# A change to a kernel

A Trainium2 kernel in raw Bass. Each change is traced through the code before it is run; then its result is given, and at the end why.

## The inputs

From the reference program:

~~~python
kernel_name = 'mk_gps_d1_gnn_r8_e2f42a'
~~~

The reference program's inputs, by name, type and shape:

~~~text
x: float32 [6250, 256]
src: int32 [200000]
dst: int32 [200000]
L0_gnn_W0: float32 [256, 256]
L0_gnn_b0: float32 [256]
L0_gnn_g0: float32 [256]
L0_gnn_beta0: float32 [256]
L0_gnn_W1: float32 [256, 256]
L0_gnn_b1: float32 [256]
L0_gnn_g1: float32 [256]
L0_gnn_beta1: float32 [256]
L0_mix_w_qkv: float32 [1536, 256]
L0_mix_w_out: float32 [256, 512]
L0_mix_b_out: float32 [256]
L0_ffn_Wr: float32 [256, 8]
L0_ffn_br: float32 [8]
L0_ffn_W1: float32 [8, 256, 512]
L0_ffn_b1: float32 [8, 512]
L0_ffn_W2: float32 [8, 512, 256]
L0_ffn_b2: float32 [8, 256]
L0_ffn_gamma: float32 [256]
L0_ffn_beta: float32 [256]
~~~

## The kernel

This version passes the check below. Parts that the changes do not touch are left out, as marked.

~~~python
from contextlib import ExitStack
import concourse.bass as bass
from concourse import mybir
F32 = mybir.dt.float32
F16 = mybir.dt.float16
BF16 = mybir.dt.bfloat16
I32 = mybir.dt.int32
U16 = mybir.dt.uint16
ALU = mybir.AluOpType
ACT = mybir.ActivationFunctionType
AX = mybir.AxisListType
P = 128
N = 6250
E = 200000
D = 256
DC = D // P
NT = 50
# ... lines 18 to 20 left out
NP = NT // 2
# ... lines 22 to 25 left out
NE, F = 8, 512
FJ = 2 * F // P
EPS = 1e-5
X_SCALE = 2048.0
CAP = float(-(-N * 5 // (4 * NE)))
LG_W = 11
W = 1 << LG_W
# ... lines 33 to 45 left out
HALF = NT // 2
# ... lines 47 to 70 left out
def loaded(nc, ap, engine, most):
    return nc.values_load_multi_w_load_instructions(
        ap, engines=(engine,), min_val=1, max_val=most,
# ... lines 74 to 80 stand in the diff
PIECE_AT = {PB[q] // 4 - (31 if q < len(PB) - 2 else 88): q for q in range(1, len(PB) - 1)}
# ... lines 82 to 100 left out
        self.eng, self.sem, self.n, self.at = eng, sem, 0, 0
    def link(self, ins):
        ins.then_inc(self.sem, 1)
        self.n += 1
        self.eng.wait_ge(self.sem, self.at + self.n)
        if not isinstance(self.at, int):
            self.eng.nop(nofuse=True)
# ... lines 108 to 130 left out
def gps_layer(nc, x, src, dst, w0, b0, g0, be0, w1, b1, g1, be1, wq, wkv, wo, bo,
              wr, br, fw1, fb1, fw2, fb2, ga, be, out):
    ctx = ExitStack()
    with ctx:
        def sb(name, shape, dt=F32):
            return ctx.enter_context(nc.sbuf_tensor(name, shape, dt))
        def sem(name):
            return ctx.enter_context(nc.semaphore(name))
# ... lines 139 to 146 left out
        xn = sb("xn", [P, NT * D])
        tabs = sb("tabs", [P, NT * XW // 2])
        ringf = sb("ring", [P, NT * P])
        big = sb("big", [P, 4096])
        xT = [sb(f"xT{b}", [P, 2 * D]) for b in range(2)]
# ... lines 152 to 158 left out
        uinv = sb("uinv", [P, NT])
        small = sb("small", [P, 320])
        msc = sb("mix_small", [P, 320])
        ident = sb("ident", [P, P])
        ones = sb("ones", [P, P])
        ones_b = sb("ones_b", [P, P], BF16)
        valid = sb("valid", [P, 1])
        eps_c = sb("eps_c", [P, 1])
        scale_c = sb("scale_c", [P, 2])
        unscale_c = sb("unscale_c", [P, 2])
# ... lines 169 to 172 left out
        fsc = sb("product_scales", [P, 16])
        zsc = sb("z_scales", [P, 2])
# ... lines 175 to 222 left out
        wq_s = tabs[:, 4096:5120]
# ... lines 224 to 230 stand in the diff
        fw_part = [outer[:, 6656 + n * 2048:6656 + (n + 1) * 2048] for n in range(3)]
        fw_max = small[:, 286:294]
        g_s = big[:, 0:512]
        gw = [big[:, 512:1024], big[:, 1024:1536]]
# ... lines 235 to 240 left out
        hp = ringf[:, 0:2048].bitcast(F16).rearrange("p (s h c) -> p s h c", s=4, h=2)
# ... lines 242 to 249 stand in the diff
        slab = [ringf[:, n * 1600:(n + 1) * 1600].bitcast(F16).rearrange("p (c r) -> p c r", r=P) for n in range(4)]
        slab_a = [outer[:, n * 1600:(n + 1) * 1600].bitcast(F16).rearrange("p (c r) -> p c r", r=P) for n in range(4)]
# ... lines 252 to 255 left out
        ps = ctx.enter_context(nc.psum_tensor("banks", [P, 4096], F32))
        bank = [ps[:, n * 512:(n + 1) * 512] for n in range(8)]
# ... lines 258 to 276 left out
        def two(ap):
            return ap.rearrange("p (t d) -> p t d", t=2)
        def both(ap):
            return ap.unsqueeze(1).to_broadcast([P, 2, D])
        def tile(buf, t, n=1):
            return buf[:, bass.ds(t * D, n * D)]
        s_edges, s_w, s_wmix = sem("edges_in"), sem("weights_in"), sem("mix_weights_in")
# ... lines 284 to 300 left out
        s_sc = sem("table_scales")
        s_sq1, s_rs1, s_nmr, s_nrm = sem("ln1_var"), sem("ln1_std"), sem("ln1_scale"), sem("ln1_done")
        s_hi = sem("table1_high")
        s_lo = [sem("table0_low"), sem("table1_low")]
        s_tab = [sem("table0_written"), sem("table1_written")]
        s_hrow = [sem("heavy_rows0"), sem("heavy_rows1")]
        s_wc = sem("kv_weights_centred")
        s_mtp, s_mxT, s_kvp, s_kvc, s_kvq, s_kvr, s_kvs, s_kn, s_dots = (
            sem("mix_transposed"), sem("mix_xT"), sem("kv_product"), sem("kv_copied"), sem("kv_squares"),
            sem("kv_var"), sem("kv_std"), sem("k_scaled"), sem("dots_added"))
        s_dd, s_mp, s_mc, s_gp, s_gc = (sem("dots_diag"), sem("m_product"), sem("m_copied"),
# ... lines 312 to 314 left out
        s_slab = [[sem(f"slab{l}_slot{n}_in") for n in range(4)] for l in range(2)]
# ... lines 316 to 326 stand in the diff
        s_gb = [sem(f"h{l}_affine") for l in range(2)]
# ... lines 328 to 333 left out
        s_wmax, s_wred, s_rowmax, s_scrow, s_scall = ([sem(f"weights{n}_in") for n in range(3)], sem("weights_reduced"), sem("maxima_in_rows"),
# ... lines 335 to 356 left out
        def _(sp):
            sp.dma_start(e_src, src).then_inc(s_edges, 16)
            sp.dma_start(e_dst, dst).then_inc(s_edges, 16)
            for n in range(5):
                w = NT // 5 * P
# ... lines 362 to 371 stand in the diff
            sp.dma_start(borow, bo).then_inc(s_w, 16)
            sp.dma_start(wr_s[:, :].rearrange("p (c e) -> p c e", c=DC), wr.rearrange("(c p) e -> p c e", p=P)).then_inc(s_w, 16)
            sp.dma_start(br_s[:, :], br).then_inc(s_w, 16)
            sp.wait_ge(s_zt, 1)
            sp.dma_start(rests.rearrange("(b p) c -> p b c", p=P), zero_t.unsqueeze(1).to_broadcast([P, RB, P])).then_inc(s_zeroed, 16)
# ... lines 377 to 510 left out
        def _(pool):
# ... lines 512 to 549 left out
            def affine(l, p):
                pool.wait_ge(s_nr[l], p + 1)
                pool.nop(nofuse=True)
                pool.tensor_tensor(two(tile(xn, p * 2, 2)), two(tile(xn, p * 2, 2)), both(gvec[l][1]),
                                   op=ALU.add).then_inc(s_gb[l], 1)
            def heavy_rows(l):
# ... lines 556 to 563 stand in the diff
                pool.wait_ge(s_xf, p + 1)
                pool.nop(nofuse=True)
                if isinstance(p, int) and p == 0:
                    pool.tensor_copy(mean_acc, tile(xn, 0, 2)).then_inc(s_macc, 1)
# ... lines 568 to 590 left out
        def _(act):
            act.wait_ge(s_const, CONSTS)
            def norm(t):
                act.activation(tile(xn, t), tile(xs, t), ACT.Identity, bias=nmr[:, t:t + 1], scale=rstd[:, t:t + 1]).then_inc(s_nrm, 1)
            def mix_xT(t):
                act.wait_ge(s_mtp, t + 1)
                if t >= 2:
# ... lines 598 to 603 stand in the diff
# ... lines 604 to 624 left out
            def window(w):
# ... lines 626 to 629 left out
# ... lines 630 to 635 stand in the diff
# ... lines 636 to 639 left out
            act.activation(rstd[:, :], var_all, ACT.Sqrt, bias=eps_c[:, :]).then_inc(s_rs1, 1)
# ... lines 641 to 685 left out
# ... lines 686 to 703 stand in the diff
                act.activation(std_of(n, b), var_of(n, b), ACT.Sqrt, bias=eps_c[:, :]).then_inc(s_std[n], 1)
            def silu(l, p):
                act.wait_ge(s_gb[l], p + 1)
                act.nop(nofuse=True)
                act.activation(tile(xn, p * 2, 2), tile(xn, p * 2, 2), ACT.Silu).then_inc(s_y[l], 1)
            def xfT(p):
                act.wait_ge(s_ft, p + 1)
                act.activation(xfp[:, p * 2:p * 2 + 2, 0:D], two(bank[XF_BANKS[p % 3]]), ACT.Copy, scale=X_SCALE).then_inc(s_fc, 1)
# ... lines 712 to 719 stand in the diff
# ... lines 720 to 723 left out
# ... lines 724 to 734 stand in the diff
# ... lines 735 to 737 left out
                    for n in range(*XF_LOWS[3]):
# ... lines 739 to 746 stand in the diff
# ... lines 747 to 794 left out
        def _(pe):
            mm = pe.matmul
            PARTS = ((0, 0), (0, 1), (1, 0))
            pe.wait_ge(s_const, CONSTS)
            def turn(keys):
                for h in range(2):
                    for c in range(h * 8, h * 8 + 8):
                        m = pe.transpose(ps[:, c * P:(c + 1) * P], keys[:, c * P:(c + 1) * P], ident[:, :])
                    yield m
# ... lines 804 to 810 stand in the diff
            def kv_product(t):
                pe.wait_ge(s_mxT, t + 1)
                if t >= 1:
                    pe.wait_ge(s_kvc, t)
                for h in range(2):
                    for c in range(DC):
# ... lines 817 to 822 stand in the diff
# ... lines 823 to 832 left out
            def window(w):
                if WINDOWS[w] == 0:
# ... lines 835 to 845 stand in the diff
                window(w)
            for n in range(ROUNDS):
                pe.wait_ge(s_rows, n + 1)
                for m in turn(sort[home[n]]):
# ... lines 850 to 856 stand in the diff
# ... lines 857 to 883 left out
            def transposes(stage_b, out_bank):
                for q in range(2 * DC):
                    m = pe.transpose(out_bank[:, q * P:(q + 1) * P], stage_b[:, q * P:(q + 1) * P], ident[:, :])
                return m
# ... lines 888 to 904 left out
            def run_turn(n):
# ... lines 906 to 913 left out
                elif n == 2:
                    m = pe.transpose(bank[7][0:1, 0:P], h_a[:, W - 1:W], ident[:, :])
# ... lines 916 to 943 stand in the diff
                for c in range(DC):
                    mm(bank[6][:, q * D:(q + 1) * D], xT[p % 2][:, (q * DC + c) * P:(q * DC + c + 1) * P],
                       g_s[:, c * D:(c + 1) * D], start=c == 0, stop=False)
                mm(bank[6][:, q * D:(q + 1) * D], ones[0:1, :], borow, start=False, stop=True).then_inc(s_op, 1)
# ... lines 948 to 965 left out
            for n in range(NG):
# ... lines 967 to 990 left out
                if n == M_AT + 12:
# ... lines 992 to 999 stand in the diff
# ... lines 1000 to 1005 left out
            def columns(l, p, b, q, cbs):
                o = bank[(b if l == 0 else 1 - b) * 2 + q]
                for cb in cbs:
                    a = slab[(q if l == 0 else 1 - q) * 2 + cb // HALF][:, cb % HALF, :]
                    if l == 0:
                        mm(o[:, 0:D + 1], a, xtab[l][:, cb, D:2 * D + 1], start=cb == 0, stop=False)
                        m = mm(o[:, 0:D], a, xtab[l][:, cb, 0:D], start=False, stop=cb == NT - 1)
                    else:
                        m = mm(o, a, xtab[l][:, cb, 0:2 * D], start=cb == 0, stop=cb == NT - 1)
                return m
            def slab_in(l, p, q, h):
                pe.wait_ge(s_slab[l][(q if l == 0 else 1 - q) * 2 + h], (p + 1) * 16 * (h + 1))
            def agg_free(l, p, q):
                if not isinstance(p, int) or p >= (2 if l else 4):
                    pe.wait_ge(s_z[l], (p - 2) * 2 + q + 1)
            def dense(l, p, b, q, h):
                if h == 0:
# ... lines 1023 to 1056 stand in the diff
                    for b in range(2):
# ... lines 1058 to 1060 left out
            for t in range(4):
# ... lines 1062 to 1091 stand in the diff
            for h in range(2):
                slab_in(1, 0, 1, h)
                columns(1, 0, 0, 1, range(h * HALF, (HALF, 46)[h]))
            pe.wait_ge(s_lo[1], NP)
            for q in range(2):
                columns(1, 0, 0, q, range(46, HEAVY))
# ... lines 1098 to 1105 stand in the diff
                pe.wait_ge(s_xf, p + 1)
                if p >= 3:
                    pe.wait_ge(s_fl, p - 2)
                transposes(xn[:, p * 2 * D:(p + 1) * 2 * D], bank[XF_BANKS[p % 3]]).then_inc(s_ft, 1)
# ... lines 1110 to 1130 stand in the diff
            pe.wait_ge(s_mrow, 1)
# ... lines 1132 to 1183 left out
        def _(dve):
# ... lines 1185 to 1271 left out
            def x_scales():
                dve.wait_ge(s_rs1, 1)
# ... lines 1274 to 1280 stand in the diff
                dve.tensor_tensor(wg, wg, small[:, 0:32].unsqueeze(2).to_broadcast([P, 32, DH]), op=ALU.add).then_inc(s_wc, 1)
                dve.memset(zeros, 0.0).then_inc(s_wc, 1)
# ... lines 1283 to 1490 left out
            def weights_max(n):
# ... lines 1492 to 1494 left out
                else:
                    part, to = fw_part[n % 3][:, 0:NE * F // P], small[:, 46:47]
                dve.tensor_reduce(to, part, axis=AX.X, op=ALU.max, apply_absolute_value=True).then_inc(s_wred, 1)
            def scale_rows(mx, to, back):
                link(dve.tensor_scalar(mx, mx, 2.0 ** -30, 2.0 ** 60, op0=ALU.max, op1=ALU.min))
                mxi = mx.bitcast(I32)
                link(dve.tensor_scalar(mxi, mxi, 0x7F800000, None, op0=ALU.bitwise_and))
                link(dve.tensor_scalar(to.bitcast(I32), mxi, -1.0, float(268 << 23), op0=ALU.mult, op1=ALU.add))
# ... lines 1503 to 1535 stand in the diff
                link(dve.tensor_scalar(small[:, 40:41], small[:, 40:41], 2.0 ** -60, 2.0 ** 60, op0=ALU.max, op1=ALU.min))
# ... lines 1537 to 1577 stand in the diff
                dve.scalar_tensor_tensor(xtab[0][:, p * 2:p * 2 + 2, D:2 * D], rows, scale_c[:, 0:1],
                                         xtab[0][:, p * 2:p * 2 + 2, 0:D], op0=ALU.mult, op1=ALU.subtract).then_inc(s_lo[0], 1)
            def beside_steps(n):
# ... lines 1581 to 1589 left out
                if n == M_AT + 17:
# ... lines 1591 to 1598 stand in the diff
# ... lines 1599 to 1617 left out
            def table_low(l, p):
                dve.wait_ge(s_hi, p + 1)
# ... lines 1620 to 1625 stand in the diff
            dve.wait_ge(s_cell, G)
            def z_tile(l, p, b, q):
                t = p * 2 + q
                was_ahead = l == 0 and isinstance(p, int) and p < 2
                if was_ahead:
# ... lines 1631 to 1640 stand in the diff
                if l == 0:
# ... lines 1642 to 1657 stand in the diff
# ... lines 1658 to 1661 left out
            def scaled(l, p, b):
# ... lines 1663 to 1665 left out
                for q in range(2):
                    t = p * 2 + q
                    ins = dve.scalar_tensor_tensor(tile(xn, t), tile(xn, t), std_of(l, b)[:, q:q + 1], gvec[l][0],
# ... lines 1669 to 1675 stand in the diff
# ... lines 1676 to 1696 left out
            def xfT_low(p):
                dve.wait_ge(s_fc, p + 1)
                dve.scalar_tensor_tensor(xfp[:, p * 2:p * 2 + 2, D:2 * D], two(bank[XF_BANKS[p % 3]]), X_SCALE,
# ... lines 1700 to 1715 stand in the diff
                scaled(1, q, 0)
                dve.wait_ge(s_nr[1], q + 1)
                dve.tensor_tensor(two(tile(xn, q * 2, 2)), two(tile(xn, q * 2, 2)), both(gvec[1][1]), op=ALU.add).then_inc(s_gb[1], 1)
# ... lines 1719 to 1726 left out
            for l in range(2):
                if l == 1:
                    link(dve.tensor_scalar(small[:, 0:NT], uinv[:, :], unscale_c[:, 1:2], None, op0=ALU.mult))
# ... lines 1730 to 1739 stand in the diff
# ... lines 1740 to 1742 left out
# ... lines 1743 to 1758 stand in the diff
                with dve.Fori(looped, (NP - 1) // 2) as i:
# ... lines 1760 to 1764 left out
                if l == 1:
# ... lines 1766 to 1772 stand in the diff
# ... lines 1773 to 1891 left out
    rows = np.zeros((NT * P, D), a["x"].dtype)
# ... lines 1893 to 1912 left out
~~~

## The check

Each version is built for the chip and then run in the instruction-level simulator with its race detector on. The run must end, and the outputs must be finite and agree with the reference within bounds. A version can fail by a data race, a semaphore race, a deadlock, NaN or inf, wrong values, a read of memory that it has not written, or a refusal by the build. The simulator fills memory that was never written with NaN and refuses most reads of bytes that still belong to an earlier tile.

## Change 1, to the kernel above

~~~diff
--- before.py
+++ after.py
@@ -74,7 +74,7 @@
         skip_runtime_bounds_check_because="one plus a cell's number, or a count of steps: both from the staircase")[1]
 def windows_before(w):
     return sum(n > 0 for n in WINDOWS[:w])
-M_AT, HEAVY_AT, SCALES_AT = 2, 26, 132
+M_AT, HEAVY_AT, SCALES_AT = 2, 26, 126
 OUT_AT = {**{140 + 8 * i: i for i in range(10)}, **{260 + 8 * i: 10 + i for i in range(11)},
           **{388 + 8 * i: 21 + i for i in range(4)}}
 TABLE_AT = {142 + 11 * i: i for i in range(NP)}
@@ -224,7 +224,6 @@
         wo_s = tabs[:, 5120:6144]
         kv = [tabs[:, 6144 + n * 1024:6144 + (n + 1) * 1024] for n in range(4)]
         kv_sq = [tabs[:, 0:1024], tabs[:, 1024:2048], ringf[:, 4096:5120], ringf[:, 5120:6144]]
-        kv_of = kv[0]
         m_s = tabs[:, 10240:11264]
         dots_s = tabs[:, 11264:11776]
         zeros = tabs[:, 11776:12288]
@@ -242,8 +241,10 @@
         gab, beb = fvec[:, 0:D], fvec[:, D:2 * D]
         brow = [big[:, 2560:2816], big[:, 2816:3072]]
         b2two = xT[0][:, :]
-        gwp = [w.bitcast(F16).rearrange("p (h c) -> p h c", h=2) for w in gw]
-        bparts = [brow[l].bitcast(BF16) for l in range(2)]
+        gwp = gw[1].bitcast(F16).rearrange("p (h c) -> p h c", h=2)
+        bparts = brow[1].bitcast(BF16)
+        gwt = big[:, 3328:3840].bitcast(F16).rearrange("p (h c) -> p h c", h=2)
+        bpart = [big[:, n * P:(n + 1) * P].bitcast(BF16) for n in range(3)]
         borow, b2row = big[0:1, 3072:3328], b2two[:, 0:D]
         stage = [big[:, 3328:3840], big[:, 0:512]]
         xTs = [t[:, :].bitcast(F16).rearrange("p (h c) -> p h c", h=2) for t in xT]
@@ -316,11 +317,9 @@
         s_half = [sem(f"slab{l}_used") for l in range(2)]
         s_back = sem("residual_back")
         s_z = [sem(f"z{l}") for l in range(2)]
-        s_zt_ = [sem(f"z{l}_transposed") for l in range(2)]
-        s_zl = [sem(f"zT{l}_low") for l in range(2)]
-        s_zc = [sem(f"zT{l}_copied") for l in range(2)]
-        s_h = [sem(f"h{l}_product") for l in range(2)]
-        s_hc = [sem(f"h{l}_copied") for l in range(2)]
+        s_yp, s_yc, s_bias = sem("first_product"), sem("first_product_copied"), sem("first_bias_added")
+        s_zt_, s_zl, s_zc = sem("z_transposed"), sem("zT_low"), sem("zT_copied")
+        s_h, s_hc = sem("h_product"), sem("h_copied")
         s_var = [sem("h0_var"), sem("h1_var"), sem("residual_var")]
         s_std = [sem("h0_std"), sem("h1_std"), sem("residual_std")]
         s_nr = [sem(f"h{l}_normalised") for l in range(2)]
@@ -362,10 +361,12 @@
                 sp.dma_start(xs[:, n * 2560:(n + 1) * 2560].rearrange("p (t d) -> p t d", d=D),
                              x[n * w:(n + 1) * w, :].rearrange("(t p) d -> p t d", p=P)).then_inc(s_x, 16)
             sp.dma_start(wkv_s.rearrange("p (c e) -> p c e", c=DC), wkv.rearrange("(c p) e -> p c e", p=P)).then_inc(s_wmix, 16)
+            sp.dma_start(gw[0].rearrange("p (c e) -> p c e", c=DC), w0.rearrange("(c p) e -> p c e", p=P)).then_inc(s_wmix, 16)
             sp.dma_start(wq_s.rearrange("p (c e) -> p c e", c=PAIRS), wq.rearrange("(c p) e -> p c e", p=P)).then_inc(s_wmix, 16)
             sp.dma_start(wo_s.rearrange("p (c e) -> p c e", c=PAIRS), wo.rearrange("(c p) e -> p c e", p=P)).then_inc(s_wmix, 16)
             for l, (w, g, b, r) in enumerate(((w0, g0, be0, b0), (w1, g1, be1, b1))):
-                sp.dma_start(gw[l].rearrange("p (c e) -> p c e", c=DC), w.rearrange("(c p) e -> p c e", p=P)).then_inc(s_w, 16)
+                if l == 1:
+                    sp.dma_start(gw[l].rearrange("p (c e) -> p c e", c=DC), w.rearrange("(c p) e -> p c e", p=P)).then_inc(s_w, 16)
                 sp.dma_start(gvec[l][0], g.to_broadcast([P, D])).then_inc(s_w, 16)
                 sp.dma_start(gvec[l][1], b.to_broadcast([P, D])).then_inc(s_w, 16)
                 sp.dma_start(brow[l], r.to_broadcast([P, D])).then_inc(s_w, 16)
@@ -556,8 +557,16 @@
                 pool.wait_ge(s_tab[l], NP * 16)
                 pool.indirect_dma_start(xtab[l][:, HEAVY, 0:2 * D], None, table[l],
                                         bass.IndirectOffsetOnAxis(ap=h_node, axis=0)).then_inc(s_hrow[l], 16)
+            def bias(p):
+                pool.tensor_tensor(two(tile(xn, p * 2, 2)), two(tile(xn, p * 2, 2)), both(brow[0]), op=ALU.add).then_inc(s_bias, 1)
             heavy_rows(0)
-            with pool.Fori(0, NP) as p:
+            pool.wait_ge(s_lo[0], NP)
+            for p in range(4):
+                bias(p)
+            with pool.Fori(0, NP - 4) as p:
+                affine(0, p)
+                bias(p + 4)
+            for p in range(NP - 4, NP):
                 affine(0, p)
             heavy_rows(1)
             def sum_rows(p):
@@ -598,6 +607,9 @@
                     act.wait_ge(s_kvp, t - 1)
                     act.wait_ge(s_xts[t % 2], t // 2 * 16)
                 act.activation(xT[t % 2][:, 0:D], bank[6][:, 0:D], ACT.Copy).then_inc(s_mxT, 1)
+            def first_rows(t):
+                act.wait_ge(s_yp, t + 1)
+                act.activation(tile(xn, t), bank[6][:, D:2 * D], ACT.Copy).then_inc(s_yc, 1)
             def kv_copies(t):
                 act.wait_ge(s_kvp, t + 1)
                 if t >= 4:
@@ -630,6 +642,7 @@
                 for t in range(WSTART[w], WSTART[w + 1]):
                     if t == 0:
                         mix_xT(0)
+                    first_rows(t)
                     kv_copies(t)
                     if t + 1 < NT:
                         mix_xT(t + 1)
@@ -686,18 +699,16 @@
             def table_high(l, p):
                 act.activation(xtab[l][:, bass.ds(p * 2, 2), 0:D], two(tile(xn, p * 2, 2)), ACT.Copy,
                                scale=scale_c[:, l:l + 1]).then_inc(s_hi, 1)
-            def zT(l, p, b):
-                act.wait_ge(s_zt_[l], p + 1)
+            def zT(p, b):
+                act.wait_ge(s_zt_, p + 1)
                 if not isinstance(p, int) or p >= 2:
-                    act.wait_ge(s_h[l], p - 1)
-                elif l == 1:
-                    act.wait_ge(s_h[0], NP)
+                    act.wait_ge(s_h, p - 1)
                 act.nop(nofuse=True)
-                act.activation(xTs[b][:, 0, :], bank[4 + b], ACT.Copy, scale=zsc[:, l:l + 1]).then_inc(s_zc[l], 1)
-            def h_rows(l, p, b):
-                act.wait_ge(s_h[l], p + 1)
+                act.activation(xTs[b][:, 0, :], bank[4 + b], ACT.Copy, scale=zsc[:, 1:2]).then_inc(s_zc, 1)
+            def h_rows(p, b):
+                act.wait_ge(s_h, p + 1)
                 act.nop(nofuse=True)
-                act.activation(tile(xn, p * 2, 2), bank[6 + b], ACT.Copy, scale=fsc[:, 12 + l:13 + l]).then_inc(s_hc[l], 1)
+                act.activation(tile(xn, p * 2, 2), bank[6 + b], ACT.Copy, scale=fsc[:, 13:14]).then_inc(s_hc, 1)
             def deviations(n, p, b):
                 act.wait_ge(s_var[n], p + 1)
                 act.nop(nofuse=True)
@@ -712,8 +723,6 @@
             for n in range(2):
                 act.wait_ge(s_spill[n], sum(p % 2 == n for p in range(NP)) * 16)
             def first_layer(p, b):
-                zT(0, p, b)
-                h_rows(0, p, b)
                 deviations(0, p, b)
                 silu(0, p)
                 act.wait_ge(s_y[0], p + 1)
@@ -724,11 +733,11 @@
             act.dma_start(res.rearrange("p (t d) -> p t d", d=D), spill.rearrange("(t p) d -> p t d", p=P)).then_inc(s_back, 16)
             def second_layer(p, b):
                 if isinstance(p, int) and p == NP - 1:
-                    zT(1, p, b)
+                    zT(p, b)
                     deviations(2, p - 1, 1 - b)
                     for n in range(*XF_LOWS[0]):
                         xfT(n)
-                    h_rows(1, p, b)
+                    h_rows(p, b)
                     deviations(1, p, b)
                     for n in range(*XF_LOWS[1]):
                         xfT(n)
@@ -739,8 +748,8 @@
                         xfT(n)
                     deviations(2, p, b)
                     return
-                zT(1, p, b)
-                h_rows(1, p, b)
+                zT(p, b)
+                h_rows(p, b)
                 deviations(1, p, b)
                 silu(1, p)
                 if not isinstance(p, int) or p < NP - 2:
@@ -804,7 +813,7 @@
             def mix_transposes(t):
                 pe.wait_ge(s_nrm, t + 1)
                 if t >= 1:
-                    pe.wait_ge(s_mxT, t)
+                    pe.wait_ge(s_yc, t)
                 for c in range(DC):
                     m = pe.transpose(bank[6][:, c * P:(c + 1) * P], xn[:, t * D + c * P:t * D + (c + 1) * P], ident[:, :])
                 m.then_inc(s_mtp, 1)
@@ -817,6 +826,12 @@
                         m = mm(bank[4 + h], xT[t % 2][:, c * P:(c + 1) * P],
                                wkv_s[:, c * 1024 + h * 512:c * 1024 + (h + 1) * 512], start=c == 0, stop=c == DC - 1)
                 m.then_inc(s_kvp, 1)
+            def first_product(t):
+                pe.wait_ge(s_mxT, t + 1)
+                for c in range(DC):
+                    m = mm(bank[6][:, D:2 * D], xT[t % 2][:, c * P:(c + 1) * P], gw[0][:, c * D:(c + 1) * D],
+                           start=c == 0, stop=c == DC - 1)
+                m.then_inc(s_yp, 1)
             def dots(t):
                 pe.wait_ge(s_kn, t + 1)
                 b = kv[t % 4]
@@ -835,11 +850,12 @@
                     return
                 for t in range(WSTART[w], WSTART[w + 1]):
                     dots_to(t - 4)
+                    first_product(t)
                     kv_product(t)
                     if t + 1 < NT:
                         mix_transposes(t + 1)
                 dots_to(WSTART[w])
-            pe.wait_ge(s_wc, 2)
+            pe.wait_ge(s_wc, 3)
             mm(bank[7], zeros[:, 0:P], zeros, start=True, stop=False)
             mix_transposes(0)
             for w in range(ROW_WINDOWS):
@@ -850,7 +866,7 @@
                     m.then_inc(s_turned, 1)
                 window(ROW_WINDOWS + n)
             pe.wait_ge(s_first, 1)
-            pe.wait_ge(s_mxT, NT)
+            pe.wait_ge(s_yc, NT)
             mm(bank[6][:, 0:1], shift, chunk_end[:, CH:CH + 1], start=True, stop=True).then_inc(s_firstp, 1)
             dots_to(NT)
             mm(bank[7], zeros[:, 0:P], zeros, start=False, stop=True).then_inc(s_dots, 1)
@@ -916,28 +932,28 @@
                 else:
                     m = pe.transpose(bank[7][:, 0:1], r_end[:, 0:P], ident[0:1, 0:1])
                 m.then_inc(s_runt, 1)
-            def weight_scales():
-                pe.wait_ge(s_wred, 1)
-                for n in range(2):
-                    m = mm(bank[7][0:1, n * P:(n + 1) * P], small[:, 47 + n:48 + n], ident[:, :], start=True, stop=True)
-                m.then_inc(s_rowmax, 1)
+            def first_scale(n):
+                if n == 0:
+                    pe.wait_ge(s_wred, 1)
+                    mm(bank[7][0:1, 0:P], small[:, 48:49], ident[:, :], start=True, stop=True).then_inc(s_rowmax, 1)
+                    return
                 pe.wait_ge(s_scrow, 1)
-                mm(bank[5][:, 0:2], ones[0:1, :], fsc[0:1, 3:5], start=True, stop=True)
-                mm(bank[5][:, 2:4], ones[0:1, :], fsc[0:1, 8:10], start=True, stop=True).then_inc(s_scall, 1)
-            def expert_maxima():
+                mm(bank[7][:, 256:257], ones[0:1, :], fsc[0:1, 4:5], start=True, stop=True)
+                mm(bank[7][:, 257:258], ones[0:1, :], fsc[0:1, 9:10], start=True, stop=True).then_inc(s_scall, 1)
+            def weight_maxima():
                 pe.wait_ge(s_wred, 11)
-                for n in range(3):
+                for n in range(4):
                     m = mm(bank[7][0:1, n * P:(n + 1) * P], small[:, 44 + n:45 + n], ident[:, :], start=True, stop=True)
                 m.then_inc(s_rowmax, 1)
-            def expert_scales():
+            def weight_scales():
                 pe.wait_ge(s_scrow, 2)
-                mm(bank[7][:, 384:387], ones[0:1, :], fsc[0:1, 0:3], start=True, stop=True)
-                mm(bank[7][:, 387:390], ones[0:1, :], fsc[0:1, 5:8], start=True, stop=True).then_inc(s_scall, 1)
+                mm(bank[7][:, 384:388], ones[0:1, :], fsc[0:1, 0:4], start=True, stop=True)
+                mm(bank[7][:, 388:392], ones[0:1, :], fsc[0:1, 5:9], start=True, stop=True).then_inc(s_scall, 1)
             def out_product(p, q):
                 if q == 0:
                     if p == 0:
-                        pe.wait_ge(s_sc, 3)
-                        pe.wait_ge(s_w, 16 * 11)
+                        pe.wait_ge(s_gc, 1)
+                        pe.wait_ge(s_w, 16 * 10)
                     else:
                         pe.wait_ge(s_oa, p)
                     pe.wait_ge(s_xtin[p % 2], 16 * (p // 2 + 1))
@@ -992,8 +1008,8 @@
                     g_products()
                 if n in (HEAVY_AT + 1, HEAVY_AT + 7, HEAVY_AT + 13, HEAVY_AT + 19):
                     run_turn((n - HEAVY_AT) // 6)
-                if n == SCALES_AT - 1:
-                    weight_scales()
+                if n in (SCALES_AT + 1, SCALES_AT + 7):
+                    first_scale((n - SCALES_AT) // 6)
                 for m_ahead, (k, cb) in enumerate(AHEAD):
                     if ahead_group(m_ahead) == n:
                         ahead(k, cb)
@@ -1023,34 +1039,36 @@
                     agg_free(l, p, q)
                 slab_in(l, p, q, h)
                 columns(l, p, b, q, range(h * HALF, (h + 1) * HALF)).then_inc(s_half[l], 1)
-            def z_transposes(l, p, b):
-                pe.wait_ge(s_z[l], p * 2 + 2)
+            def z_transposes(p, b):
+                pe.wait_ge(s_z[1], p * 2 + 2)
                 if not isinstance(p, int) or p >= 2:
-                    pe.wait_ge(s_zl[l], p - 1)
-                transposes(stage[b], bank[4 + b]).then_inc(s_zt_[l], 1)
-            def product(l, p, b):
-                pe.wait_ge(s_zl[l], p + 1)
+                    pe.wait_ge(s_zl, p - 1)
+                transposes(stage[b], bank[4 + b]).then_inc(s_zt_, 1)
+            def product(p, b):
+                pe.wait_ge(s_zl, p + 1)
                 if not isinstance(p, int) or p >= 2:
-                    pe.wait_ge(s_hc[l], p - 1)
-                mm(bank[6 + b], ones_b[0:3, :], bparts[l][0:3, :], start=True, stop=False)
+                    pe.wait_ge(s_hc, p - 1)
+                mm(bank[6 + b], ones_b[0:3, :], bparts[0:3, :], start=True, stop=False)
                 for q in range(2):
                     for c in range(DC):
                         for x, w in PARTS:
                             m = mm(bank[6 + b][:, q * D:(q + 1) * D], xTs[b][:, x, (q * DC + c) * P:(q * DC + c + 1) * P],
-                                   gwp[l][:, w, c * D:(c + 1) * D], start=False, stop=q == 1 and c == DC - 1 and x == 1)
-                m.then_inc(s_h[l], 1)
+                                   gwp[:, w, c * D:(c + 1) * D], start=False, stop=q == 1 and c == DC - 1 and x == 1)
+                m.then_inc(s_h, 1)
             def pair(l, p, b):
                 dense(l, p, b, 0, 0)
                 dense(l, p, b, 0, 1)
-                z_transposes(l, p - 1, 1 - b)
+                if l == 1:
+                    z_transposes(p - 1, 1 - b)
                 first = l == 0 and isinstance(p, int) and p == 5
                 if first:
-                    pe.wait_ge(s_hc[0], 4)
-                    expert_maxima()
+                    pe.wait_ge(s_z[0], 4)
+                    weight_maxima()
                 dense(l, p, b, 1, 0)
                 if first:
-                    expert_scales()
-                product(l, p - 1, 1 - b)
+                    weight_scales()
+                if l == 1:
+                    product(p - 1, 1 - b)
                 dense(l, p, b, 1, 1)
             def middle(l, first):
                 with pe.Fori(first, (NP - 1) // 2) as i:
@@ -1062,30 +1080,19 @@
                 mm(bank[4 + t][:, 0:D + 1], rest_a[t], xtab[0][:, HEAVY, D:2 * D + 1], start=False, stop=False, skip_group_check=True)
                 mm(bank[4 + t][:, 0:D], rest_a[t], xtab[0][:, HEAVY, 0:D], start=False, stop=True, skip_group_check=True).then_inc(s_ahead, 1)
             dense(0, 2, 0, 0, 1)
-            z_transposes(0, 0, 0)
             dense(0, 2, 0, 1, 0)
-            pe.wait_ge(s_z[0], 4)
-            product(0, 0, 0)
-            z_transposes(0, 1, 1)
             dense(0, 2, 0, 1, 1)
-            product(0, 1, 1)
             for p in range(3, 6):
                 pair(0, p, p % 2)
             middle(0, 3)
             dense(0, NP - 1, 0, 0, 0)
             dense(0, NP - 1, 0, 0, 1)
-            z_transposes(0, NP - 2, 1)
             pe.wait_ge(s_z[0], 2 * NP - 2)
             pe.wait_ge(s_lo[1], NP - 5)
             slab_in(1, 0, 0, 0)
-            columns(1, 0, 0, 0, range(0, 12))
-            product(0, NP - 2, 1)
-            columns(1, 0, 0, 0, range(12, 16))
-            z_transposes(0, NP - 1, 0)
-            columns(1, 0, 0, 0, range(16, HALF))
+            columns(1, 0, 0, 0, range(0, HALF))
             slab_in(1, 0, 0, 1)
             columns(1, 0, 0, 0, range(HALF, 30))
-            product(0, NP - 1, 0)
             for cb in range(30, 46, 2):
                 pe.wait_ge(s_lo[1], cb // 2 + 1)
                 columns(1, 0, 0, 0, range(cb, cb + 2))
@@ -1098,8 +1105,7 @@
             pe.wait_ge(s_hrow[1], 16)
             for q in range(2):
                 columns(1, 0, 0, q, range(HEAVY, NT)).then_inc(s_half[1], 2)
-            pe.wait_ge(s_zl[0], NP)
-            pe.wait_ge(s_hc[0], NP)
+            pe.wait_ge(s_z[0], 2 * NP)
             pair(1, 1, 1)
             middle(1, 1)
             def xf_transposes(p):
@@ -1110,21 +1116,21 @@
             agg_free(1, NP - 1, 0)
             slab_in(1, NP - 1, 0, 0)
             columns(1, NP - 1, 0, 0, range(0, 12))
-            z_transposes(1, NP - 2, 1)
+            z_transposes(NP - 2, 1)
             columns(1, NP - 1, 0, 0, range(12, HALF)).then_inc(s_half[1], 1)
-            product(1, NP - 2, 1)
+            product(NP - 2, 1)
             dense(1, NP - 1, 0, 0, 1)
             pe.wait_ge(s_z[1], 2 * NP - 2)
             xf_transposes(0)
-            z_transposes(1, NP - 1, 0)
+            z_transposes(NP - 1, 0)
             xf_transposes(1)
             xf_transposes(2)
-            product(1, NP - 1, 0)
+            product(NP - 1, 0)
             for p in range(3, XF_EARLY):
                 xf_transposes(p)
             pe.wait_ge(s_macc, NP - 1)
             pe.wait_ge(s_xf, NP)
-            pe.wait_ge(s_zl[1], NP)
+            pe.wait_ge(s_zl, NP)
             for q in range(2):
                 mm(bank[4][0:1, 0:D], ones[:, 0:1], mean_acc[:, q * D:(q + 1) * D], start=q == 0, stop=False)
             mm(bank[4][0:1, 0:D], valid[:, :], tile(xn, LAST), start=False, stop=True).then_inc(s_mean, 1)
@@ -1274,7 +1280,11 @@
                 link(dve.reciprocal(rstd[:, :], rstd[:, :]))
                 dve.scalar_tensor_tensor(nmr[:, :], mean_all, -1.0, rstd[:, :], op0=ALU.mult, op1=ALU.mult).then_inc(s_nmr, 1)
             def centre_kv():
-                dve.wait_ge(s_wmix, 48)
+                dve.wait_ge(s_wmix, 64)
+                gwv = gw[0].rearrange("p (c e) -> p c e", c=DC)
+                link(dve.tensor_reduce(small[:, 32:32 + DC], gwv, axis=AX.X, op=ALU.add))
+                link(dve.tensor_scalar(small[:, 32:32 + DC], small[:, 32:32 + DC], -1.0 / D, None, op0=ALU.mult))
+                dve.tensor_tensor(gwv, gwv, small[:, 32:32 + DC].unsqueeze(2).to_broadcast([P, DC, D]), op=ALU.add).then_inc(s_wc, 1)
                 wg = wkv_s.rearrange("p (g e) -> p g e", e=DH)
                 link(dve.tensor_reduce(small[:, 0:32], wg, axis=AX.X, op=ALU.add))
                 link(dve.tensor_scalar(small[:, 0:32], small[:, 0:32], -1.0 / DH, None, op0=ALU.mult))
@@ -1503,33 +1513,39 @@
                 dve.tensor_scalar(back.bitcast(I32), mxi, -float(14 << 23), None, op0=ALU.add).then_inc(s_scrow, 1)
             def row_maxima(mx, count):
                 link(dve.tensor_reduce(mx, bank[7][0:1, 0:count * P].rearrange("o (n p) -> o n p", p=P), axis=AX.X, op=ALU.max))
-            def expert_maxima():
+            def weight_maxima():
                 dve.wait_ge(s_wred, 10)
                 dve.tensor_reduce(small[:, 44:46], fw_max.rearrange("p (n h) -> p n h", h=4), axis=AX.X, op=ALU.max).then_inc(s_wred, 1)
                 dve.wait_ge(s_rowmax, 2)
-                mx = small[0:1, 308:311]
-                row_maxima(mx, 3)
+                mx = small[0:1, 308:312]
+                row_maxima(mx, 4)
                 link(dve.scalar_tensor_tensor(mx[:, 2:3], mx[:, 0:1], 256.0, mx[:, 2:3], op0=ALU.mult, op1=ALU.add))
-                scale_rows(mx, fsc[0:1, 0:3], fsc[0:1, 5:8])
-            def expert_scales():
+                scale_rows(mx, fsc[0:1, 0:4], fsc[0:1, 5:9])
+            def weight_scales():
                 dve.wait_ge(s_scall, 2)
-                dve.tensor_copy(fsc[:, 0:3], bank[7][:, 384:387])
-                link(dve.tensor_copy(fsc[:, 5:8], bank[7][:, 387:390]))
+                dve.tensor_copy(fsc[:, 0:4], bank[7][:, 384:388])
+                link(dve.tensor_copy(fsc[:, 5:9], bank[7][:, 388:392]))
                 dve.tensor_scalar(fsc[:, 10:11], fsc[:, 5:6], 1.0 / X_SCALE, None, op0=ALU.mult)
                 link(dve.tensor_tensor(fsc[:, 11:12], fsc[:, 6:7], fsc[:, 7:8], op=ALU.mult))
-            def weight_scales():
-                dve.wait_ge(s_w, 16 * 11)
-                dve.memset(scale_c[:, 0:1], X_SCALE)
-                link(dve.memset(unscale_c[:, 0:1], 1.0 / X_SCALE))
-                dve.sem_inc(s_sc, 1)
-                for l in range(2):
-                    gwv = gw[l].rearrange("p (c e) -> p c e", c=DC)
-                    link(dve.tensor_reduce(small[:, 0:DC], gwv, axis=AX.X, op=ALU.add))
-                    link(dve.tensor_reduce(small[:, DC:DC + 1], brow[l], axis=AX.X, op=ALU.add))
-                    link(dve.tensor_scalar(small[:, 0:DC + 1], small[:, 0:DC + 1], -1.0 / D, None, op0=ALU.mult))
-                    link(dve.tensor_tensor(gwv, gwv, small[:, 0:DC].unsqueeze(2).to_broadcast([P, DC, D]), op=ALU.add))
-                    link(dve.tensor_scalar(brow[l], brow[l], small[:, DC:DC + 1], None, op0=ALU.add))
-                    link(dve.tensor_reduce(small[:, 47 + l:48 + l], gw[l], axis=AX.X, op=ALU.max, apply_absolute_value=True))
+            def first_scale(n):
+                if n == 0:
+                    dve.wait_ge(s_w, 16 * 10)
+                    dve.memset(uinv[:, NT - 1:NT], 0.0)
+                    dve.tensor_reduce(small[:, 48:49], gw[0], axis=AX.X, op=ALU.max, apply_absolute_value=True).then_inc(s_wred, 1)
+                    link(dve.tensor_reduce(small[:, 0:1], brow[0], axis=AX.X, op=ALU.add))
+                    link(dve.tensor_scalar(small[:, 0:1], small[:, 0:1], -1.0 / D, None, op0=ALU.mult))
+                    link(dve.tensor_scalar(brow[0], brow[0], small[:, 0:1], None, op0=ALU.add))
+                elif n == 1:
+                    dve.wait_ge(s_rowmax, 1)
+                    mx = small[0:1, 311:312]
+                    row_maxima(mx, 1)
+                    link(dve.tensor_scalar(mx, mx, 256.0, None, op0=ALU.mult))
+                    scale_rows(mx, fsc[0:1, 4:5], fsc[0:1, 9:10])
+                else:
+                    dve.wait_ge(s_scall, 1)
+                    dve.tensor_copy(scale_c[:, 0:1], bank[7][:, 256:257])
+                    link(dve.tensor_copy(unscale_c[:, 0:1], bank[7][:, 257:258]))
+            def second_scale():
                 link(dve.tensor_reduce(small[:, 40:41], gvec[0][0], axis=AX.X, op=ALU.max, apply_absolute_value=True))
                 link(dve.tensor_reduce(small[:, 41:42], gvec[0][1], axis=AX.X, op=ALU.max, apply_absolute_value=True))
                 link(dve.scalar_tensor_tensor(small[:, 40:41], small[:, 40:41], 16.0, small[:, 41:42], op0=ALU.mult, op1=ALU.add))
@@ -1537,41 +1553,38 @@
                 bits = small[:, 42:43].bitcast(I32)
                 link(dve.tensor_scalar(bits, small[:, 40:41].bitcast(I32), 0x7F800000, None, op0=ALU.bitwise_and))
                 link(dve.tensor_scalar(scale_c[:, 1:2].bitcast(I32), bits, -1.0, float(268 << 23), op0=ALU.mult, op1=ALU.add))
-                link(dve.tensor_scalar(unscale_c[:, 1:2].bitcast(I32), bits, -float(14 << 23), None, op0=ALU.add))
-                dve.sem_inc(s_sc, 1)
-                dve.sem_inc(s_wred, 1)
-                dve.wait_ge(s_rowmax, 1)
-                mx = small[0:1, 311:313]
-                row_maxima(mx, 2)
-                scale_rows(mx, fsc[0:1, 3:5], fsc[0:1, 8:10])
-                dve.wait_ge(s_scall, 1)
-                dve.tensor_copy(fsc[:, 3:5], bank[5][:, 0:2])
-                link(dve.tensor_copy(fsc[:, 8:10], bank[5][:, 2:4]))
-                link(dve.tensor_scalar(zsc[:, :], scale_c[:, :], 0.5, None, op0=ALU.mult))
-                link(dve.scalar_tensor_tensor(fsc[:, 12:14], unscale_c[:, :], 2.0, fsc[:, 8:10], op0=ALU.mult, op1=ALU.mult))
-                link(dve.tensor_tensor(fsc[:, 14:16], zsc[:, :], fsc[:, 3:5], op=ALU.mult))
-                part = [kv_of[:, n * P:(n + 1) * P].bitcast(BF16) for n in range(3)]
-                gwt = kv_of[:, 512:1024].bitcast(F16).rearrange("p (h c) -> p h c", h=2)
-                for l in range(2):
-                    link(dve.tensor_scalar(gwt[:, 0, :], gw[l], fsc[:, 3 + l:4 + l], None, op0=ALU.mult))
-                    link(dve.scalar_tensor_tensor(gwt[:, 1, :], gw[l], fsc[:, 3 + l:4 + l], gwt[:, 0, :], op0=ALU.mult, op1=ALU.subtract))
-                    link(dve.tensor_copy(gwp[l], gwt))
-                    link(dve.tensor_scalar(brow[l], brow[l], fsc[:, 14 + l:15 + l], None, op0=ALU.mult))
-                    for n in range(3):
-                        link(dve.tensor_copy(part[n], brow[l]))
-                        if n < 2:
-                            link(dve.tensor_tensor(brow[l], brow[l], part[n], op=ALU.subtract))
-                    for n in reversed(range(3)):
-                        link(dve.tensor_copy(bparts[l][0:n + 1, :].rearrange("p (t d) -> p t d", t=2),
-                                             part[n][0:n + 1, :].unsqueeze(1).to_broadcast([n + 1, 2, D])))
-                dve.memset(uinv[:, NT - 1:NT], 0.0)
-                dve.sem_inc(s_sc, 1)
+                dve.tensor_scalar(unscale_c[:, 1:2].bitcast(I32), bits, -float(14 << 23), None, op0=ALU.add).then_inc(s_sc, 1)
+                dve.wait_ge(s_sc, 1)
+            def centre_second():
+                gwv = gw[1].rearrange("p (c e) -> p c e", c=DC)
+                link(dve.tensor_reduce(small[:, 0:DC], gwv, axis=AX.X, op=ALU.add))
+                link(dve.tensor_reduce(small[:, DC:DC + 1], brow[1], axis=AX.X, op=ALU.add))
+                link(dve.tensor_scalar(small[:, 0:DC + 1], small[:, 0:DC + 1], -1.0 / D, None, op0=ALU.mult))
+                link(dve.tensor_tensor(gwv, gwv, small[:, 0:DC].unsqueeze(2).to_broadcast([P, DC, D]), op=ALU.add))
+                link(dve.tensor_scalar(brow[1], brow[1], small[:, DC:DC + 1], None, op0=ALU.add))
+                link(dve.tensor_reduce(small[:, 47:48], gw[1], axis=AX.X, op=ALU.max, apply_absolute_value=True))
+            def second_weights():
+                link(dve.tensor_scalar(zsc[:, 1:2], scale_c[:, 1:2], 0.5, None, op0=ALU.mult))
+                link(dve.scalar_tensor_tensor(fsc[:, 13:14], unscale_c[:, 1:2], 2.0, fsc[:, 8:9], op0=ALU.mult, op1=ALU.mult))
+                link(dve.tensor_tensor(fsc[:, 15:16], zsc[:, 1:2], fsc[:, 3:4], op=ALU.mult))
+                link(dve.tensor_scalar(gwt[:, 0, :], gw[1], fsc[:, 3:4], None, op0=ALU.mult))
+                link(dve.scalar_tensor_tensor(gwt[:, 1, :], gw[1], fsc[:, 3:4], gwt[:, 0, :], op0=ALU.mult, op1=ALU.subtract))
+                link(dve.tensor_copy(gwp, gwt))
+                link(dve.tensor_scalar(brow[1], brow[1], fsc[:, 15:16], None, op0=ALU.mult))
+                for n in range(3):
+                    link(dve.tensor_copy(bpart[n], brow[1]))
+                    if n < 2:
+                        link(dve.tensor_tensor(brow[1], brow[1], bpart[n], op=ALU.subtract))
+                for n in reversed(range(3)):
+                    link(dve.tensor_copy(bparts[0:n + 1, :].rearrange("p (t d) -> p t d", t=2),
+                                         bpart[n][0:n + 1, :].unsqueeze(1).to_broadcast([n + 1, 2, D])))
             def mixed(p):
                 dve.wait_ge(s_op, 2 * p + 2)
                 dve.wait_ge(s_xin[p % 2], 16 * (p // 2 + 1))
                 dve.tensor_tensor(xin[p % 2], xin[p % 2], bank[6], op=ALU.add).then_inc(s_oa, 1)
             def table0(p):
                 if p == 0:
+                    dve.wait_ge(s_yc, NT)
                     dve.memset(xtab[0][:, :, 2 * D:XW], 1.0)
                 rows = two(tile(xn, p * 2, 2))
                 link(dve.tensor_scalar(xtab[0][:, p * 2:p * 2 + 2, 0:D], rows, scale_c[:, 0:1], None, op0=ALU.mult))
@@ -1591,8 +1604,8 @@
                     g_copy()
                 if n >= HEAVY_AT and (n - HEAVY_AT) % 6 == 0 and n <= HEAVY_AT + 24:
                     runs((n - HEAVY_AT) // 6)
-                if n == SCALES_AT:
-                    weight_scales()
+                if n in (SCALES_AT, SCALES_AT + 6, SCALES_AT + 12):
+                    first_scale((n - SCALES_AT) // 6)
                 if n - 7 in OUT_AT:
                     mixed(OUT_AT[n - 7])
                 if n in TABLE_AT:
@@ -1620,6 +1633,8 @@
                 dve.nop(nofuse=True)
                 dve.scalar_tensor_tensor(xtab[l][:, bass.ds(p * 2, 2), D:2 * D], two(tile(xn, p * 2, 2)), scale_c[:, l:l + 1],
                                          xtab[l][:, bass.ds(p * 2, 2), 0:D], op0=ALU.mult, op1=ALU.subtract).then_inc(s_lo[l], 1)
+            second_scale()
+            centre_second()
             for n in range(2):
                 dve.wait_ge(s_spill[n], sum(p % 2 == n for p in range(NP)) * 16)
             dve.wait_ge(s_step, STEPS)
@@ -1631,10 +1646,10 @@
                     dve.wait_ge(s_ahead, t + 1)
                 else:
                     dve.wait_ge(s_half[l], t * 2 + 2)
-                if not isinstance(p, int) or p >= 2:
-                    dve.wait_ge(s_zt_[l], p - 1)
-                elif l == 1:
-                    dve.wait_ge(s_zt_[0], NP)
+                if l == 0:
+                    dve.wait_ge(s_bias, p + 1)
+                elif not isinstance(p, int) or p >= 2:
+                    dve.wait_ge(s_zt_, p - 1)
                 dve.nop(nofuse=True)
                 agg = bank[4 + t] if was_ahead else bank[(b if l == 0 else 1 - b) * 2 + q]
                 u = small[:, bass.ds(t, 1)]
@@ -1642,16 +1657,17 @@
                     link(dve.tensor_scalar(uinv[:, bass.ds(t, 1)], agg[:, D:D + 1], 0.25, None, op0=ALU.max))
                     link(dve.reciprocal(uinv[:, bass.ds(t, 1)], uinv[:, bass.ds(t, 1)]))
                     link(dve.tensor_scalar(u, uinv[:, bass.ds(t, 1)], unscale_c[:, 0:1], None, op0=ALU.mult))
-                z, rows = stage[b][:, q * D:(q + 1) * D], tile(xn, t)
+                rows = tile(xn, t)
+                z = stage[b][:, q * D:(q + 1) * D] if l == 1 else rows
                 if l == 1:
                     link(dve.scalar_tensor_tensor(z, agg[:, D:2 * D], u, rows, op0=ALU.mult, op1=ALU.add))
                     rows = z
                 dve.scalar_tensor_tensor(z, agg[:, 0:D], u, rows, op0=ALU.mult, op1=ALU.add).then_inc(s_z[l], 1)
-            def z_low(l, p, b):
-                dve.wait_ge(s_zc[l], p + 1)
+            def z_low(p, b):
+                dve.wait_ge(s_zc, p + 1)
                 dve.nop(nofuse=True)
-                dve.scalar_tensor_tensor(xTs[b][:, 1, :], bank[4 + b], zsc[:, l:l + 1], xTs[b][:, 0, :],
-                                         op0=ALU.mult, op1=ALU.subtract).then_inc(s_zl[l], 1)
+                dve.scalar_tensor_tensor(xTs[b][:, 1, :], bank[4 + b], zsc[:, 1:2], xTs[b][:, 0, :],
+                                         op0=ALU.mult, op1=ALU.subtract).then_inc(s_zl, 1)
             def variances_of(n, buf, p, b):
                 for q in range(2):
                     ins = dve.bn_stats(stats_of(n, b, q), tile(buf, p * 2 + q))
@@ -1669,7 +1685,10 @@
                                                    op0=ALU.mult, op1=ALU.mult)
                 ins.then_inc(s_nr[l], 1)
             def normal_h(l, p, b):
-                dve.wait_ge(s_hc[l], p + 1)
+                if l == 0:
+                    dve.wait_ge(s_z[0], p * 2 + 2)
+                else:
+                    dve.wait_ge(s_hc, p + 1)
                 dve.nop(nofuse=True)
                 variances_of(l, xn, p, b)
                 scaled(l, p, b)
@@ -1700,16 +1719,16 @@
                                          xfp[:, p * 2:p * 2 + 2, 0:D], op0=ALU.mult, op1=ALU.subtract).then_inc(s_fl, 1)
             def last_pairs():
                 p, q = NP - 2, NP - 1
-                z_low(1, p, 1)
+                z_low(p, 1)
                 normal_h(1, p, 1)
                 z_tile(1, q, 0, 0)
                 dve.tensor_copy(stage[0][:, D:2 * D], tile(xn, NT - 1)).then_inc(s_z[1], 1)
                 outcome_sums(p, 1)
-                z_low(1, q, 0)
+                z_low(q, 0)
                 outcome_scaled(p, 1)
                 for n in range(*XF_LOWS[0]):
                     xfT_low(n)
-                dve.wait_ge(s_hc[1], q + 1)
+                dve.wait_ge(s_hc, q + 1)
                 variances_of(1, xn, q, 0)
                 for n in range(*XF_LOWS[1]):
                     xfT_low(n)
@@ -1730,10 +1749,12 @@
                     dve.wait_ge(s_back, 16)
                 def layer(p, b):
                     z_tile(l, p, b, 0)
-                    z_low(l, p - 1, 1 - b)
+                    if l == 1:
+                        z_low(p - 1, 1 - b)
                     normal_h(l, p - 1, 1 - b)
                     if isinstance(p, int) and p == NP - 1:
-                        dve.tensor_copy(stage[b][:, D:2 * D], tile(xn, NT - 1)).then_inc(s_z[l], 1)
+                        dve.wait_ge(s_bias, NP)
+                        dve.sem_inc(s_z[0], 1)
                     else:
                         z_tile(l, p, b, 1)
                     outcome(l, p - 1, 1 - b)
@@ -1743,16 +1764,16 @@
                 if l == 0:
                     z_tile(0, 1, 1, 0)
                     z_tile(0, 1, 1, 1)
-                    z_low(0, 0, 0)
                     normal_h(0, 0, 0)
                     outcome(0, 0, 0)
                     for p in range(2, 5):
                         layer(p, p % 2)
                         for n in range((p - 2) * 3, (p - 1) * 3):
                             weights_max(n)
-                    expert_maxima()
+                    weight_maxima()
                     layer(5, 1)
-                    expert_scales()
+                    weight_scales()
+                    second_weights()
                 else:
                     layer(1, 1)
                 first, looped = ch.n, 3 if l == 0 else 1
@@ -1766,7 +1787,6 @@
                     last_pairs()
                     break
                 layer(NP - 1, 0)
-                z_low(l, NP - 1, 0)
                 normal_h(l, NP - 1, 0)
                 outcome(l, NP - 1, 0)
             dve.wait_ge(s_mean, 1)
~~~

### Trace

1. Hunks in order.
- SCALES_AT becomes 126.
- `kv_of` goes. `gwp` and `bparts` become `gw[1]`/`brow[1]` only. `gwt` is big 3328:3840 and `bpart` big 0:384.
- Per-layer semaphores collapse; `s_yp`, `s_yc`, `s_bias` are new.
- The w0 load moves from `s_w` (now 10 DMAs) to `s_wmix` (now 4).
- Pool gains `bias`.
- ACT gains `first_rows`; layer 0's `zT`/`h_rows` go.
- PE gains `first_product` into bank 6 columns 256:512; `s_wc` wait is 3; scale matmuls are split; layer 0's transposes and products go.
- DVE centres `gw[0]` early, splits the scales, adds `second_scale`, `centre_second`, `second_weights`, and writes layer 0's z in place in xn.

2. Load counts. `s_wmix`: wkv, w0, wq, wo give 64, and `dve.wait_ge(s_wmix, 64)` takes all four. `s_w`: layer 0 gives three, layer 1 four, then bo, wr, br: 10, matching both printed `16 * 10` waits. `s_wc` gets one from gw, one from wg, one from zeros: 3, the PE's wait. `gw[0]` is therefore centred before its first matmul.

3. Does bank 6 collide between PE and ACT in the new product? For t=0: transposes write 0:256, `mix_xT(0)` waits s_mtp 1 and copies, and `first_product(0)` waits s_mxT 1 before writing 256:512. ACT's `first_rows(0)` waits s_yp 1, while PE goes on to banks 4 and 5. `mix_transposes(1)` waits s_yc 1. At t=25 the values are 26 and at t=49 they are 50; the later matmul into bank 6 waits `s_yc, NT`. The Trainium skill forbids two engines on one bank and quadrant at once; each handover here has a wait.

4. Do operands survive? `first_rows(t)` overwrites xn tile t, whose transposes finished before s_mtp t+1 and hence before s_yp. xT[t%2] is rewritten by `mix_xT(t+2)` after s_kvp t+1, and kv_product(t) follows first_product(t) on PE, where matmuls complete in program order. On ACT the order first_rows, kv_copies, mix_xT(t+1) meets PE's first_product, kv_product, transposes; no cycle appears.

5. Scale steps. DVE at 126 raises s_wred to 1; PE at 127 writes bank 7 row 0 and raises s_rowmax to 1; DVE at 132 reads it and raises s_scrow to 1; PE at 133 writes columns 256:258 and raises s_scall; DVE at 138 copies them. Each wait refers to an earlier step. Table 0 starts at 142, after the copy. The `ahead` body is left out, but its operand xtab is written by DVE after 138. Numerically 256·max|w0| bounds y for 256 normalised terms of norm at most 16, and `268 << 23` minus the exponent bits brings that to between 2^14 and 2^15, inside fp16.

6. `out_product` loses s_sc 3 and waits s_gc 1 and s_w 160: g_s through the former, borow through the latter. The g_copy body is left out. The only other things s_sc carried, scale constants and layer weights, are not read by out_product.

7. Pool bias. It waits s_lo[0] 25, so all readings of xn by table0 are finished, and table0 itself waited s_yc 50. Biases 0 to 3 run, then the loop p=0..20 does affine p and bias p+4 (4 to 24), then affines 21 to 24. Could DVE and Pool lock? `z_tile(0,4)` needs s_bias 5, which follows affine(0), which needs s_nr[0] 1; normal_h(0,0) ran before layer 2. In general layer p needs s_nr p-3, raised in layer p-2. At p=24, affine(20) needs s_nr 21, raised in layer 21. No cycle. brow[0] was centred at 126 on DVE, ahead of s_lo.

8. In-place z. `z_tile` waits s_bias p+1, then reads agg from PSUM and rows from SBUF: one PSUM input, legal. normal_h waits s_z[0] 2p+2 before bn_stats. Does the last `dve.sem_inc(s_z[0], 1)` let a wait pass early? It stands after z_tile(48) and all of normal_h(23); the next wait is 50, which needs both the tile's increment and this one. PE's wait for 48 needs only tiles 0 to 47. Tile 49 is all padding, since 49·128 = 6272 exceeds 6250, and holds bias; `s_bias, NP` orders that write before bn_stats. Layer 1 leaves through `last_pairs` and break, so the hard-coded s_z[0] is right.

9. Weight scales at p=5. s_wred: 1, plus nine weights_max calls gives 10, plus one gives 11. PE waits s_z[0] 4, so tiles 0 to 3 have been read out of banks 4 to 7. Maxima fill bank 7 columns 0:512 of row 0; the broadcast into 384:392 waits s_scrow 2, after row_maxima read them. DVE copies after s_scall 2. small column 47 comes from centre_second; u would reach column 47 only at t=47, long after. fsc 3 and 8 are index 3 of the four, the gw[1] pair used by second_weights.

10. Aliases. gwt is stage[0] and bpart lies in stage[1] and g_s. stage is written only in layer 1 now, by the same DVE after linked instructions. g_s was last read by out_product, and `mixed` waited s_op for every pair. bparts is 512 bf16 over brow[1]'s 1024 bytes, copied from separate parts. PE's product reaches these through s_zl, raised later by DVE.

11. Banks at the layer change. columns(1,0,...) use banks 2 and 3 after s_z[0] 48; pair(1,1,1) uses 0 and 1 after s_z[0] 50, which covers the reading of tile 48 in bank 0. xTs in layer 1 drops its wait on s_h[0]; ACT's wait on s_zt_ follows DVE, which had waited out every out_product. Left-out waits on s_sc or s_w cannot be judged.

12. Forecast: the riskiest new access is Pool adding bias into xn beside DVE's in-place z. It is closed by `pool.wait_ge(s_lo[0], NP)` on one side and `dve.wait_ge(s_bias, p + 1)` on the other. No printed line gives a failure; a pass is expected, with left-out waits as the remaining doubt.

Verdict before the run: it passes the check (chance of passing: 77 in 100).

### Result

The version passed the check. It also gave the right result on a Trainium2 chip.

## Why change 1 passed

A near version failed with a data race:

~~~text
PsumBankConflict: PSUM bank conflict (core 0): PE WRITE(banks) and the earlier Activation READ(banks) both use PSUM bank 6, partitions 0-31, and nothing orders them: the earlier instruction is Activation instruction #1072 and engine PE is only synchronized with Activation instructions through #1055.
Prior Instruction I-8331 : ACT Activation wait:S[first_product]>=50 out=[dt.float32@xn_set+12544:[[12800, 128], [1, 256]]] in=[dt.float32@banks_set+3328:[[4096, 128], [1, 256]], 0, 1, 0] func=ActivationFunctionType.Copy  update:S[first_product_copied]++1
[cut]
~~~

From that version to this one:

~~~diff
--- before.py
+++ after.py
@@ -867,5 +867,5 @@
                 window(ROW_WINDOWS + n)
             pe.wait_ge(s_first, 1)
-            pe.wait_ge(s_mxT, NT)
+            pe.wait_ge(s_yc, NT)
             mm(bank[6][:, 0:1], shift, chunk_end[:, CH:CH + 1], start=True, stop=True).then_inc(s_firstp, 1)
             dots_to(NT)
~~~

One easy break is the tail of bank 6. For every tile, PE's `first_product(t)` writes columns 256:512, and ACT's `first_rows(t)` copies them out after the copy that raises `s_mxT`. Inside the loop, `mix_transposes` holds the next write with `pe.wait_ge(s_yc, t)`. After tile 49 no `mix_transposes` call follows, and the next PE write to the bank is `mm(bank[6][:, 0:1], shift, ...)`. `pe.wait_ge(s_yc, NT)` keeps that write behind all 50 copies.

The near version waits `s_mxT, NT` there. Its 50th increment comes from `mix_xT(49)`, which is issued before `first_rows(49)` and proves nothing about it. The message names that read: `wait:S[first_product]>=50`, bank offset 3328 = 6·512 + 256, xn offset 12544 = 49·256. PE is ordered with ACT only through #1055, likely `mix_xT(49)`, while the read is #1072. The PE writer is not named; it is likely the `shift` matmul, since that is the only place where the versions differ.

The columns are disjoint (0:1 against 256:512), yet the rule goes by bank and partitions. The message states it, and the Trainium skill's PSUM page agrees: two engines on one bank and quadrant collide whatever the address.

The trace in hindsight. Step 3 decided it: it followed bank 6 to t=49 and noted that "the later matmul into bank 6 waits `s_yc, NT`", the exact line on which the near version differs.

Step 7 has a false line: "layer p needs s_nr p-3, raised in layer p-2". `layer(p)` calls `normal_h` for p-1, so s_nr p-3 comes from `normal_h` of p-4, in the slot of layer p-3. The step's own case says so: s_nr 21 in layer 21 for p=24. The absence of a cycle still holds.

Step 12 ranked the Pool bias as riskiest; the near run shows that the bank 6 tail was exposed too. Steps 5, 6 and 11 rested partly on left-out bodies (`ahead`, g_copy, other waits on s_sc or s_w); the pass settles those doubts for the simulator.

To carry over. When a second product is put into a PSUM bank already in use, check that every later write to that bank by another engine, the one after the loop included, is ordered behind the last read, even where the columns are disjoint.
